# A change to a kernel

A Trainium2 kernel in raw Bass. Each change is traced through the code before it is run; then its result is given, and at the end why.

## The inputs

From the reference program:

~~~python
kernel_name = 'mk_seq_postln_d1_jaxref_r4_b520e2'
~~~

The reference program's inputs, by name, type and shape:

~~~text
L0_attn_x: float32 [2, 2048, 256]
L0_attn_Wq: float32 [256, 256]
L0_attn_Wk: float32 [256, 256]
L0_attn_Wv: float32 [256, 256]
L0_attn_u: float32 [16, 16]
L0_attn_v: float32 [16, 16]
L0_attn_Wo: float32 [256, 256]
L0_attn_bo: float32 [256]
L0_ffn_router_w: float32 [8, 256]
L0_ffn_w1_w: float32 [8, 1024, 256]
L0_ffn_w1_b: float32 [8, 1024]
L0_ffn_w2_w: float32 [8, 256, 1024]
L0_ffn_w2_b: float32 [8, 256]
L0_ffn_wg_w: float32 [8, 1024, 256]
L0_ffn_wg_b: float32 [8, 1024]
~~~

## The kernel

This version passes the check below. Parts that the changes do not touch are left out, as marked.

~~~python
from contextlib import ExitStack
import numpy as np
import concourse.bass as bass
from concourse import mybir
F32 = mybir.dt.float32
F16 = mybir.dt.float16
BF16 = mybir.dt.bfloat16
I32 = mybir.dt.int32
U32 = mybir.dt.uint32
ALU = mybir.AluOpType
ACT = mybir.ActivationFunctionType
AX = mybir.AxisListType.X
P = 128
B, S, C, H = 2, 2048, 256, 16
DK = C // H
CT = C // P
E, F = 8, 1024
FT = F // P
CH = 512
NCH = S // CH
QT = CH // P
KT = S // P
QUAD = 4
NQ = H // QUAD
NIT = B * NQ
NTOK = B * S
NT = NTOK // P
W = S + 8
BLK = 256
NBLK = NTOK * 2 // BLK + E
SCALE = 1.0 / float(DK) ** 0.5
NEG = -1.0e30
EPS = 1e-5
NSPLIT = 3 * 2 * DK
ONE_ROW = NSPLIT
BIG_ROWS = NSPLIT + 1
def constants():
    half = DK // 2
    expo = np.arange(0, DK, 2, dtype=np.float32) / np.float32(DK)
    freq = (np.float32(1.0) / np.power(np.float32(10000.0), expo).astype(np.float32)).astype(np.float64)
    tok = np.arange(S, dtype=np.float64)
    rot = np.zeros((P, 4, S), np.float32)
    for r in range(P):
        d = r % DK
        w = freq[d % half]
        for k, base in ((0, 0.0), (2, float(S))):
            ang = (tok + base) * w
            own = -np.cos(ang) if d < half else np.cos(ang)
            rot[r, k] = own
            rot[r, k + 1] = np.sin(ang)
    ang = tok[None, :] * freq[:, None]
    p = np.concatenate([np.sin(ang), np.cos(ang)], 0)
    hi = p.astype(np.float16)
    lo = (p - hi.astype(np.float64)).astype(np.float16)
    pk = np.stack([hi, lo])
    r, s = np.meshgrid(np.arange(P), np.arange(P), indexing="ij")
    gt, lt, eq = ((np.where(m, 0.0, NEG)) for m in (r > s, r < s, r == s))
    mask = np.concatenate([gt] * 4 + [lt] + [eq] * 4, 1).astype(np.float32)
    ident = np.eye(P, dtype=np.float32)
# ... lines 60 to 66 stand in the diff
        def sem(name):
            return ctx.enter_context(nc.semaphore(name))
        rot = sb("rot", [P, 4, S], F32)
        wq = sb("wq", [P, CT, C], F32)
        wqs = sb("wqs", [P, CT, C], F32)
        wk = sb("wk", [P, CT, C], F32)
        wv = sb("wv", [P, CT, C], F32)
        bias = sb("bias", [P, 3, CT], F32)
        xT = sb("xT", [P, 2, CT, CH], F32)
        stg = sb("stg", [P, 2, 8, CH], F16)
# ... lines 77 to 83 stand in the diff
        x_in = [sem(f"a_x_in{i}") for i in range(2)]
        vst_ready = sem("a_vst_ready")
        qk_ready = sem("a_qk_ready")
        v_ready = sem("a_v_ready")
        first_hi = sem("a_first_hi")
        rot_prod = sem("a_rot_prod")
        rot_sum = sem("a_rot_sum")
        rot_hi = sem("a_rot_hi")
        dve_done = sem("a_dve_done")
        pool_done = sem("a_pool_done")
# ... lines 94 to 103 stand in the diff
        @block.sync
        def _(sp):
            sp.dma_start(xT[:, 0], d["xT"][0]).then_inc(x_in[0], 16)
# ... lines 107 to 113 stand in the diff
                    nxt = b * 4 + (ch + 1) if ch < NCH - 1 else (b * 4 + 4) % 8
                    sp.dma_start(xT[:, (ch + 1) % 2], d["xT"][bass.ds(nxt, 1)].rearrange("a p t n -> p (a t) n")
                                 ).then_inc(x_in[(ch + 1) % 2], 16)
                    for ht in range(CT):
                        st = b * 8 + (2 * ch + ht)
                        row = b * C + ht * P
                        sp.wait_ge(dve_done, st + 1 + 2)
                        sp.wait_ge(pool_done, st + 1 + 2)
                        q = g["qs"].rearrange("k r n -> r k n")
                        sp.dma_start(q[bass.ds(row, P), 0:4, ch * CH + 1:(ch + 1) * CH + 1],
                                     stg[:, ht, 0:4, :]).then_inc(stored[ht], 16)
                        o = 1 if ch == 0 else 0
                        sp.dma_start(q[bass.ds(row, P), 4:6, ch * CH + o:(ch + 1) * CH],
                                     stg[:, ht, 4:6, o:]).then_inc(stored[ht], 16)
                        k = g["ks"].rearrange("k r n -> r k n")
                        sp.dma_start(k[bass.ds(row, P), :, ch * CH:(ch + 1) * CH],
                                     stg[:, ht, 6:8, :]).then_inc(stored[ht], 16)
                        sp.wait_ge(v_copied, st + 1 + 2)
                        for i in range(2):
                            tok = ch * CH + (2 * ht + i) * P
                            for_quads = g["vs"].rearrange("(a t) n -> t a n", t=S)
                            sp.dma_start(for_quads[tok:tok + P, bass.ds(b * NQ, NQ), :],
                                         vst[:, ht, i].rearrange("p (a c) n -> p a (c n)", a=NQ)
                                         ).then_inc(v_stored[ht], 16)
            for s in stored:
                sp.wait_ge(s, OUT * (B * NCH + 1))
            with nc.allow_non_contiguous_dma(reason="one column"):
                q = g["qs"]
                for dst, src in ((0, 0), (1, 1), (2, 2), (3, 3), (4, 2), (5, 3)):
                    sp.dma_start(q[dst, :, 0:1], q[src, :, S:S + 1]).then_inc(misc, 16)
# ... lines 144 to 148 left out
        def _(pe):
            pe.wait_ge(const_in, 16 * NCONST)
            with pe.Fori(0, B) as b:
                for ch in range(NCH):
                    xp = ch % 2
                    pe.wait_ge(x_in[xp], b * 32 + 16 * (ch // 2 + 1))
                    for ht in range(CT):
                        st = b * 8 + (2 * ch + ht)
                        pe.wait_ge(dve_done, st - 1 + 2)
                        pe.wait_ge(first_hi, 2 * (st - 1) + 4)
                        for n, w in enumerate((wq, wqs, wk)):
                            for ct in range(CT):
                                last = nc.tensor.matmul(pq[:, ht, n, :], w[:, ct, ht * P:(ht + 1) * P],
                                                        xT[:, xp, ct, :], start=(ct == 0), stop=(ct == CT - 1))
                        last.then_inc(qk_ready, 1)
                        pe.wait_ge(v_copied, st - 1 + 2)
                        for i in range(2):
                            for ct in range(CT):
                                t = 2 * ht + i
                                last = nc.tensor.matmul(pv[:, ht, i, :], xT[:, xp, ct, t * P:(t + 1) * P],
                                                        wv[:, ct, :], start=(ct == 0), stop=(ct == CT - 1))
# ... lines 170 to 175 stand in the diff
            act.sem_inc(v_copied, 2)
            with act.Fori(0, B) as b:
                for ch in range(NCH):
                    for ht in range(CT):
                        st = b * 8 + (2 * ch + ht)
                        use = b * 4 + ch
                        act.wait_ge(qk_ready, st + 1)
                        act.wait_ge(stored[ht], OUT * use + OUT)
                        nc.scalar.activation(stg[:, ht, 0, :], pq[:, ht, 0, :], ACT.Identity, bias=bias[:, 0, ht:ht + 1]
                                             ).then_inc(first_hi, 1)
                        nc.scalar.activation(stg[:, ht, 6, :], pq[:, ht, 2, :], ACT.Copy).then_inc(first_hi, 1)
                        act.wait_ge(v_ready, st + 1)
                        act.wait_ge(v_stored[ht], VOUT * use + VOUT)
                        nc.scalar.activation(vst[:, ht, :, :, 0:DK],
                                             pv[:, ht].rearrange("p i (h d) -> p i h d", h=H), ACT.Copy
                                             ).then_inc(v_copied, 1)
                        for n in range(2):
                            act.wait_ge(rot_sum, 2 * st + (n + 1))
                            nc.scalar.activation(stg[:, ht, 2 + 2 * n, :], turned[:, ht, n, :], ACT.Copy
                                                 ).then_inc(rot_hi, 1)
# ... lines 196 to 202 stand in the diff
            dve.wait_ge(const_in, 16 * NCONST)
            with dve.Fori(0, B) as b:
                for ch in range(NCH):
                    for ht in range(CT):
# ... lines 207 to 212 stand in the diff
                            if n == 0:
                                dve.wait_ge(first_hi, 2 * st + 1 + 4)
                            nc.vector.scalar_tensor_tensor(
                                out=prod[:, ht, n, :], in0=pq[:, ht, n % 2, :], scalar=bias[:, 1 + n % 2, ht:ht + 1],
                                in1=rot[:, n, cols], op0=ALU.add, op1=ALU.mult).then_inc(rot_prod, 1)
                        dve.wait_ge(first_hi, 2 * st + 2 + 4)
                        dve.wait_ge(stored[ht], OUT * use + OUT)
                        nc.vector.scalar_tensor_tensor(
                            out=stg[:, ht, 1, :], in0=pq[:, ht, 0, :], scalar=bias[:, 0, ht:ht + 1],
                            in1=stg[:, ht, 0, :], op0=ALU.add, op1=ALU.subtract)
                        nc.vector.tensor_tensor(stg[:, ht, 7, :], pq[:, ht, 2, :], stg[:, ht, 6, :], ALU.subtract
                                                ).then_inc(dve_done, 1)
        @block.gpsimd
        def _(pool):
            pool.sem_inc(pool_done, 2)
            for s in stored:
# ... lines 229 to 238 stand in the diff
                        st = b * 8 + (2 * ch + ht)
                        for n in range(2):
                            pool.wait_ge(rot_prod, 4 * st + (n + 3))
                            nc.gpsimd.tensor_tensor(turned[:, ht, n, :], prod[:, ht, 2 * n, :],
                                                    prod[:, ht, 2 * n + 1, :], ALU.add).then_inc(rot_sum, 1)
                        for n in range(2):
                            pool.wait_ge(rot_hi, 2 * st + (n + 1))
# ... lines 246 to 253 stand in the diff
        def sem(name):
            return ctx.enter_context(nc.semaphore(name))
        NMAX = QUAD * QT * 5
        SLOTS = NMAX + 2
        STEPS = KT + 2
        TILES = 2 * STEPS
        NM = 3
# ... lines 261 to 275 stand in the diff
        summed = sb("summed", [P, CH], F32)
        rsum = sb("rsum", [P, QT, QUAD], F32)
# ... lines 278 to 286 stand in the diff
        kexp_in = [sem(f"b_kexp_in{i}") for i in range(4)]
        scores = sem("b_scores")
        exped = sem("b_exped")
        pv_done = sem("b_pv_done")
        evacuated = sem("b_evacuated")
        slot_full = sem("b_slot_full")
# ... lines 293 to 295 left out
        LOW, HIGH, SUP = range(3)
# ... lines 297 to 308 left out
            (2, k) for k in range(TURN_LAG, LEAD)]
        def number(n, pos, last):
            if last == "before":
                return pos
            if last and n == NIT * NCH - 1:
                return len(BEFORE) + SLOTS * (n - 1) + len(entries(True, False)) + pos
# ... lines 315 to 320 stand in the diff
                row = it * 4 * DK
                k = 0
                for cls in range(3):
                    for part3, half in ((0, 0), (1, 0), (2, 1)):
                        base = 32 * part3
                        src = g["qs"][half, bass.ds(row, 4 * DK), c * CH:(c + 1) * CH]
                        sp.dma_start(qop[base:base + DK, c, cls], src.rearrange("(h r) n -> r h n", h=QUAD)
                                     ).then_inc(q_in[c], 16)
                        kind = 2 * (1 if cls == LOW else 2) + half
                        if cls != SUP:
                            src = g["qs"][kind, bass.ds(row, 4 * DK), c * CH:(c + 1) * CH]
                            sp.dma_start(qop[base + DK:base + 2 * DK, c, cls], src.rearrange("(h r) n -> r h n", h=QUAD)
                                         ).then_inc(q_in[c], 16)
                        elif c == 0:
                            src = g["qs"][2 + half, bass.ds(row, 4 * DK), 0:1]
# ... lines 336 to 373 stand in the diff
                    n = it * NCH + c
# ... lines 375 to 397 stand in the diff
        @block.tensor
        def _(pe):
            def max_tile(c, i, k, bank):
                h, qt = divmod(i, QT)
                T = c * QT + qt
                q = lambda cls: qop[0:NSPLIT, c, cls, h, qt * P:(qt + 1) * P]
                if k < 4:
                    others = [t for t in range(KT) if t != T][4 * k:4 * k + 4]
                    col = 0
                    while others:
# ... lines 408 to 412 left out
                        last = nc.tensor.matmul(bank[:, col:col + width], q(cls), kmax[0:NSPLIT, h, run[0] * P:run[0] * P + width],
                                                start=True, stop=True, skip_group_check=True)
                        col += width
                else:
                    for n, cls in enumerate((LOW, HIGH, SUP)):
                        nc.tensor.matmul(bank[:, n * P:(n + 1) * P], q(cls), kmax[0:NSPLIT, h, T * P:(T + 1) * P],
                                         start=(n == 0), stop=False, skip_group_check=True)
                    last = nc.tensor.matmul(bank[:, 0:3 * P], identb[:, :], mask[:, 3 * P:6 * P],
                                            start=False, stop=True, skip_group_check=True)
                last.then_inc(slot_full, 1)
            def score_tile(c, t, pair, buf):
                for j in range(2):
                    h = 2 * pair + j
                    out = sc_ps[:, buf, j, :]
                    q = lambda cls, a, b: qop[0:BIG_ROWS, c, cls, h, a:b]
                    k = lambda kt: kexp[0:BIG_ROWS, h, kt * P:(kt + 1) * P]
                    if t < KT:
                        split = min(max(t - c * QT, 0), QT) * P
                        if t >= (c + 1) * QT:
                            split = CH
# ... lines 433 to 436 left out
                        if split < CH:
                            last = nc.tensor.matmul(out[:, split:CH], k(t), q(LOW, split, CH), start=True,
                                                    stop=not on_diag, skip_group_check=True)
                        if on_diag:
                            last = nc.tensor.matmul(out[:, split:split + P], identb[:, :], mask[:, 4 * P:5 * P],
                                                    start=False, stop=True, skip_group_check=True)
                    else:
                        cls, m = (HIGH, 0) if t == KT else (SUP, 5)
# ... lines 445 to 447 left out
                        last = nc.tensor.matmul(out[:, :], identb[:, :], mask[:, m * P:(m + 4) * P],
                                                start=False, stop=True, skip_group_check=True)
                last.then_inc(scores, 1)
            def values(c, t):
                for n in ([None] if t < KT else range(QT)):
                    for h in range(QUAD):
                        kt = t if t < KT else c * QT + n
                        cols = slice(0, CH) if t < KT else slice(n * P, (n + 1) * P)
                        last = nc.tensor.matmul(acc[32 * h:32 * h + 32, cols], vals[:, kt, h, :],
                                                prob[:, (2 * t + h // 2) % NP, h % 2, cols],
# ... lines 458 to 463 left out
            def needs_q(it, c):
                pe.wait_ge(q_in[c], (it + 1) * 16 * q_total[c])
            def emit(it, c, n, pos, entry, last):
                if entry == "maxima":
                    pe.wait_ge(max_done, n + 2)
                    bank = take_bank(n, pos, last)
# ... lines 470 to 475 stand in the diff
                    mm.then_inc(slot_full, 1)
                else:
                    off, k = entry
                    nit, nc_ = it + (c + off) // NCH, (c + off) % NCH
                    if k == 0:
                        needs_q(nit, nc_)
                    if nc_ == 0 and k % (QT * 5) == 0:
                        pe.wait_ge(kmax_in[k // (QT * 5)], (nit + 1) * 16 * 3)
                    max_tile(nc_, k // 5, k % 5, take_bank(n, pos, last))
            def first_scores(it, c, n):
                pe.wait_ge(m_in[c], (it + 1) * 16 * 3)
                pe.wait_ge(kexp_in[0], (it + 1) * 16 * 4)
# ... lines 488 to 496 stand in the diff
            def turn(it, last):
                for c in range(NCH):
                    n = it * NCH + c
                    nit, nc_ = (it, c + 1) if c < NCH - 1 else (it + 1, 0)
                    more = not (last and c == NCH - 1)
                    seq = body_entries(c, last)
# ... lines 503 to 512 left out
                    for t in range(1, STEPS + 1):
                        if t < STEPS:
                            if t < KT and t % 4 == 0:
                                pe.wait_ge(kexp_in[t // 4], (it + 1) * 16 * 4)
# ... lines 517 to 530 left out
            turn(NIT - 1, True)
            pe.wait_ge(evacuated, NIT * NCH + 2)
            pe.wait_ge(slot_free, number(NIT * NCH - 1, 1, True) + NM)
            for qt in range(QT):
                mm = nc.tensor.transpose(mx_ps[:, 0, qt * P:(qt + 1) * P], summed[:, qt * P:(qt + 1) * P], ident[:, :])
            mm.then_inc(slot_full, 1)
        @block.scalar
# ... lines 538 to 543 stand in the diff
                    if pair == 0:
                        act.wait_ge(pv_done, n * STEPS + t - 1 + 2)
                    nc.scalar.activation(prob[:, (2 * t + pair) % NP, :, :], sc_ps[:, pair, :, :], ACT.Exp, scale=SCALE
                                         ).then_inc(exped, 1)
            exp_step(0, 0, 0)
            def turn(it, last):
                for c in range(NCH):
# ... lines 551 to 554 left out
                        exp_step((c + 1) % NCH, n + 1, 0)
                    act.wait_ge(pv_done, (n + 1) * STEPS + 2)
                    seq = body_entries(c, last)
                    act.wait_ge(slot_full, number(n, seq.index("output"), last) + 1)
                    nc.scalar.activation(summed[:, :], acc[:, :], ACT.Copy).then_inc(evacuated, 1)
            with act.Fori(0, NIT - 1) as it:
                turn(it, False)
# ... lines 562 to 573 stand in the diff
                dve.wait_ge(slot_full, num + 1)
                bank = mx_ps[:, bank_no, :].rearrange("p (a h d) -> p a h d", a=QT, d=32)
                nc.vector.reciprocal(rsum[:, :, :], bank[:, :, :, DK]).then_inc(own, 1)
                dve.wait_ge(own, links)
                nc.vector.tensor_tensor(
                    heads_out[:, c_, :, bass.ds(turn_, 1), :].rearrange("p a o (h d) -> p a (o h) d", d=DK),
                    bank[:, :, :, 0:DK], rsum[:, :, :].unsqueeze(3).to_broadcast([P, QT, QUAD, DK]), ALU.mult
                    ).then_inc(slot_free, 1)
            def drain(it, c, n, seq, last):
                for pos, entry in enumerate(seq):
# ... lines 584 to 588 left out
                    if entry == "maxima":
                        nc.vector.tensor_copy(nmaxT[:, (c + 1) % 2, :], mx_ps[0:QUAD * QT, pos % NM, 0:P]
# ... lines 591 to 595 left out
                    width = CH if k % 5 < 3 else 3 * P
# ... lines 597 to 602 left out
            def turn(it, last):
                for c in range(NCH):
                    drain(it, c, it * NCH + c, body_entries(c, last), last)
            with dve.Fori(0, NIT - 1) as it:
                turn(it, False)
            turn(NIT - 1, True)
            divide_output(NIT, 0, 0, number(NIT * NCH - 1, 1, True))
# ... lines 610 to 617 stand in the diff
    return [((0, 1), (0, 1), S - 1), ((1, P), (0, 1), 0), ((0, P), (1, QT), P - 1)]
def rows_of(t, run, start):
    (a, z), (q0, q1), _ = run
    n = (z - a) * (q1 - q0)
    return t[bass.ds(start, n)].rearrange("(q p) n -> p q n", q=q1 - q0)
def stage_norm(nc, d, g, heads_out, x1, logits):
    with ExitStack() as ctx:
        def sb(name, shape, dt):
            return ctx.enter_context(nc.sbuf_tensor(name, shape, dt))
        def sem(name):
            return ctx.enter_context(nc.semaphore(name))
        GROUPS = B * NCH
        LAG = 2
        wo = sb("wo", [P, CT, C], F32)
        rw = sb("rw", [P, CT, E], F32)
        bo = sb("bo", [P, C], F32)
        ident = sb("identc", [P, P], F32)
        xres = sb("xres", [P, 2, QT, C], F32)
        xbias = sb("xbias", [P, 2, QT, C], F32)
        headsT = sb("headsT", [P, 2, QT, CT, P], F32)
        res = sb("res", [P, 2, QT, C], F32)
# ... lines 639 to 644 left out
        y_ps = ctx.enter_context(nc.psum_tensor("y_ps", [P, QT, C], F32))
        n_ps = ctx.enter_context(nc.psum_tensor("n_ps", [P, QT, CT, P], F32))
        l_ps = ctx.enter_context(nc.psum_tensor("l_ps", [P, CH], F32))
        const_in = sem("c_const_in")
# ... lines 649 to 664 left out
        def _(sp):
            sp.dma_start(ident[:, :], d["c_ident"]).then_inc(const_in, 16)
            sp.dma_start(wo[:, :, :], d["Wo"].rearrange("(t p) n -> p t n", p=P)).then_inc(const_in, 16)
            sp.dma_start(bo[:, :], d["bo"].to_broadcast([P, C])).then_inc(const_in, 16)
            sp.dma_start(rw[:, :, :], d["rw"].rearrange("(t p) n -> p t n", p=P)).then_inc(const_in, 16)
            for m in range(GROUPS):
# ... lines 671 to 673 left out
                for run in place_rows(c):
                    (a, z), (q0, q1), row = run
                    sp.dma_start(xres[a:z, m % 2, q0:q1], rows_of(d["x"], run, b * S + row)).then_inc(x_in[m % 2], 16)
        @block.gpsimd
        def _(pool):
            pool.wait_ge(const_in, 64)
            for m in range(GROUPS):
# ... lines 681 to 684 left out
                nc.gpsimd.tensor_tensor(xbias[:, m % 2], xres[:, m % 2],
                                        bo[:, :].unsqueeze(1).to_broadcast([P, QT, C]), ALU.add).then_inc(biased, 1)
        @block.tensor
        def _(pe):
            pe.wait_ge(const_in, 64)
            for m in range(GROUPS + LAG):
                r = m - LAG
                if m < GROUPS:
# ... lines 693 to 695 left out
                    for qt in range(QT):
                        for ct in range(CT):
                            at = (1 + b * NQ + 2 * ct)
                            two = heads_out[:, c, qt, at:at + 2, :].rearrange("p a n -> p (a n)")
                            last = nc.tensor.transpose(t_ps[:, qt, ct, :], two, ident[:, :])
                    last.then_inc(headsT_ps, 1)
                if r >= 0:
# ... lines 703 to 705 left out
                    for qt in range(QT):
                        for ct in range(CT):
                            last = nc.tensor.transpose(n_ps[:, qt, ct, :], x1[:, r * QT + qt, ct * P:(ct + 1) * P], ident[:, :])
# ... lines 709 to 770 left out
def load_weights(eng, d, w, e, par):
    for n, name in enumerate(("wg", "w1")):
        eng.dma_start(w["raw"][:, par, n].rearrange("p (t f) -> p t f", t=CT),
                      d[name][bass.ds(e, 1)].rearrange("a (t p) f -> p (a t) f", p=P)).then_inc(w["in"][par], 16)
    eng.dma_start(w["raw"][:, par, 2].rearrange("p (t n) -> p t n", t=FT),
                  d["w2"][bass.ds(e, 1)].rearrange("a (t p) n -> p (a t) n", p=P)).then_inc(w["in"][par], 16)
def stage_route(nc, d, g, w, x1, logits, gates, slots, bounds):
    with ExitStack() as ctx:
        def sb(name, shape, dt):
            return ctx.enter_context(nc.sbuf_tensor(name, shape, dt))
        def sem(name):
            return ctx.enter_context(nc.semaphore(name))
        full = [P, NT, E]
        order = sb("order", full, F32)
        before = sb("before", [P, P], F32)
# ... lines 786 to 790 left out
        both = sb("both", full, F32)
# ... lines 792 to 800 left out
        const_in = sem("d_const_in")
# ... lines 802 to 810 left out
        def _(sp):
            sp.dma_start(order[:, :, :].rearrange("p t e -> p (t e)"), d["c_order"]).then_inc(const_in, 16)
            sp.dma_start(before[:, :], d["c_before"]).then_inc(const_in, 16)
        @block.scalar
        def _(act):
# ... lines 816 to 820 left out
            for n in range(3):
                last = nc.scalar.activation(w["half"][:, 0, n, 0, :], w["raw"][:, 0, n, :], ACT.Copy)
# ... lines 823 to 830 left out
        def _(dve):
# ... lines 832 to 836 left out
            def wide(ap):
                return ap.unsqueeze(2).to_broadcast(full)
# ... lines 839 to 846 left out
            dve.wait_ge(const_in, 32)
# ... lines 848 to 866 left out
            link(V.tensor_scalar(need[:, :], run[:, a, NT - 1], float(BLK - 1), None, ALU.add))
            link(V.tensor_copy(needi[:, :], need[:, :]))
            link(V.tensor_single_scalar(needi[:, :], needi[:, :], BLK.bit_length() - 1, ALU.arith_shift_right))
# ... lines 870 to 882 left out
            link(V.scalar_tensor_tensor(out=rank[:, :, :], in0=need[:, :].unsqueeze(1).to_broadcast(full),
                                        scalar=float(BLK), in1=rank[:, :, :], op0=ALU.mult, op1=ALU.add))
# ... lines 885 to 890 left out
            for n in range(3):
                last = V.tensor_tensor(w["half"][:, 0, n, 1, :], w["raw"][:, 0, n, :], w["half"][:, 0, n, 0, :], ALU.subtract)
            last.then_inc(w["low"], 1)
        @block.gpsimd
        def _(pool):
            for k in range(2):
                pool.wait_ge(placed, k + 1)
                for t in range(NT):
                    pool.indirect_dma_start(out=g["xs"], out_offset=bass.IndirectOffsetOnAxis(ap=slots[:, k, t:t + 1], axis=0),
                                            in_=x1[:, t, :], in_offset=None).then_inc(sent, 16)
            pool.wait_ge(sent, 16 * 2 * NT)
def stage_experts(nc, d, g, w, bounds):
    with ExitStack() as ctx:
        def sb(name, shape, dt):
            return ctx.enter_context(nc.sbuf_tensor(name, shape, dt))
        def sem(name):
            return ctx.enter_context(nc.semaphore(name))
        raw, wh, w_in, w_high, w_low = w["raw"], w["half"], w["in"], w["high"], w["low"]
        ball = sb("ball", [P, 2, E, FT], F32)
        bcur = sb("bcur", [P, 2, 2, FT], F32)
        b2 = sb("b2", [P, E, C], F32)
        ident = sb("idente", [P, P], F32)
        xin = sb("xin", [P, 2, C], F32)
        xh = sb("xh", [P, 2, CT, BLK], F16)
        act_out = sb("act_out", [P, 4, BLK], F32)
        hid = sb("hid", [P, 4, BLK], F32)
        hh = sb("hh", [P, FT, 2, BLK], F16)
        yout = sb("yout", [P, 2, C], F32)
        gu = ctx.enter_context(nc.psum_tensor("gu", [P, 4, 2, BLK], F32))
        y_ps = ctx.enter_context(nc.psum_tensor("ye_ps", [P, 2, C], F32))
        x_ps = ctx.enter_context(nc.psum_tensor("xe_ps", [P, CT, BLK], F32))
        const_in = sem("e_const_in")
# ... lines 923 to 939 left out
        def span(eng, e):
            lo = eng.value_load(bounds[0:1, bass.ds(e, 1)], min_val=0, max_val=NBLK - 1)
            hi = eng.value_load(bounds[0:1, bass.ds(e + E, 1)], min_val=1, max_val=NBLK)
            return lo, hi
        @block.sync
        def _(sp):
            def load_x(blk):
                sp.dma_start(xin[:, :, :], g["xs"][bass.ds(blk * BLK, BLK)].rearrange("(i p) n -> p i n", p=P)
                             ).then_inc(x_in, 16)
            sp.dma_start(ident[:, :], d["c_ident"]).then_inc(const_in, 16)
            load_x(0)
            sp.dma_start(ball[:, 0], d["bg"]).then_inc(const_in, 16)
            sp.dma_start(ball[:, 1], d["b1"]).then_inc(const_in, 16)
            sp.dma_start(b2[:, :, :].rearrange("p e n -> p (e n)"), d["b2"].to_broadcast([P, E * C])).then_inc(const_in, 16)
            sp.wait_ge(x_turned, 1)
            load_x(1)
            with sp.Fori(0, E // 2) as pair:
                for par in range(2):
                    lo, hi = span(sp, pair * 2 + par)
                    with sp.Fori(lo, hi) as blk:
# ... lines 960 to 962 left out
                        sp.dma_start(g["ys"][bass.ds(blk * BLK, BLK)].rearrange("(i p) n -> p i n", p=P), yout[:, :, :]
# ... lines 964 to 970 left out
        def _(pe):
            def turn_x(blk):
                pe.wait_ge(x_in, blk * 16 + 16)
                pe.wait_ge(x_low, blk + 1)
                for i in range(2):
                    for ct in range(CT):
                        last = nc.tensor.transpose(x_ps[:, ct, i * P:(i + 1) * P], xin[:, i, ct * P:(ct + 1) * P], ident[:, :])
# ... lines 978 to 990 left out
            def down_product(blk, f, par):
# ... lines 992 to 994 left out
                for i in range(2):
                    for k, (wp, hp) in enumerate(PARTS):
                        last = nc.tensor.matmul(y_ps[:, i, :], hh[:, f, hp, i * P:(i + 1) * P],
                                                wh[:, par, 2, wp, f * C:(f + 1) * C],
# ... lines 999 to 1001 left out
            pe.wait_ge(const_in, 64)
# ... lines 1003 to 1060 left out
        def _(dve):
# ... lines 1062 to 1069 left out
            dve.wait_ge(const_in, 64)
            turned_low(0)
            with dve.Fori(0, E // 2) as pair:
                for par in range(2):
                    e = pair * 2 + par
                    lo, hi = span(dve, e)
                    nc.vector.tensor_copy(bcur[:, par], ball[:, :, bass.ds(e, 1), :].rearrange("p k a f -> p k (a f)")
# ... lines 1077 to 1079 left out
                    with dve.Fori(lo, hi) as blk:
# ... lines 1081 to 1093 left out
                        nc.vector.tensor_tensor(yout[:, :, :], y_ps[:, :, :],
                                                b2[:, bass.ds(e, 1), :].to_broadcast([P, 2, C]), ALU.add).then_inc(y_ready, 1)
def stage_combine(nc, d, g, x1, gates, slots, out):
    with ExitStack() as ctx:
        def sb(name, shape, dt):
            return ctx.enter_context(nc.sbuf_tensor(name, shape, dt))
        def sem(name):
            return ctx.enter_context(nc.semaphore(name))
        ya = sb("ya", [P, NT, C], F32)
        yb = sb("yb", [P, NT, C], F32)
# ... lines 1104 to 1115 left out
        def _(pool):
            for t in range(NT):
                for k, y in enumerate((ya, yb)):
                    pool.indirect_dma_start(out=y[:, t, :], out_offset=None, in_=g["ys"],
                                            in_offset=bass.IndirectOffsetOnAxis(ap=slots[:, k, t:t + 1], axis=0)
                                            ).then_inc(got[t // QT], 16)
        @block.vector
        def _(dve):
            for m in range(B * NCH):
                tiles = range(m * QT, (m + 1) * QT)
                some = slice(m * QT, (m + 1) * QT)
# ... lines 1127 to 1151 left out
        def _(act):
            for m in range(B * NCH):
                some = slice(m * QT, (m + 1) * QT)
# ... lines 1155 to 1157 left out
        def _(sp):
            n = 0
            for m in range(B * NCH):
                b, c = divmod(m, NCH)
                sp.wait_ge(normed, m + 1)
                for run in place_rows(c):
                    (a, z), (q0, q1), row = run
                    sp.dma_start(rows_of(out, run, b * S + row), ya[a:z, m * QT + q0:m * QT + q1, :]).then_inc(out_done, 16)
                    n += 1
            sp.wait_ge(out_done, 16 * n)
def build(nc, d, out):
    g = scratch(nc)
# ... lines 1170 to 1183 stand in the diff
                "raw": inner.enter_context(nc.sbuf_tensor("raw", [P, 2, 3, CT * F], F32)),
                "half": inner.enter_context(nc.sbuf_tensor("half", [P, 2, 3, 2, CT * F], F16)),
                "in": [inner.enter_context(nc.semaphore(f"w_in{i}")) for i in range(2)],
                "high": inner.enter_context(nc.semaphore("w_high")),
                "low": inner.enter_context(nc.semaphore("w_low")),
            }
# ... lines 1190 to 1192 left out
def layouts(i):
    swap = np.arange(C).reshape(H, 2, DK // 2)[:, ::-1].reshape(C)
    x = np.ascontiguousarray(i["L0_attn_x"]).reshape(NTOK, C)
    cols = lambda a: a.reshape(CT, P).T
    u, v = i["L0_attn_u"].reshape(C), i["L0_attn_v"].reshape(C)
    out = {
        "x": x,
        "xT": x.reshape(B * NCH, CH, CT, P).transpose(0, 3, 2, 1),
        "Wq": i["L0_attn_Wq"], "Wqs": i["L0_attn_Wq"][:, swap], "Wk": i["L0_attn_Wk"], "Wv": i["L0_attn_Wv"],
        "Wo": i["L0_attn_Wo"], "bo": i["L0_attn_bo"].reshape(1, C),
        "uv": np.stack([cols(u), cols(v), cols(v[swap])], 1),
# ... lines 1204 to 1207 left out
        "b2": i["L0_ffn_w2_b"].reshape(1, E * C),
# ... lines 1209 to 1211 left out
def scratch(nc, kind="Internal"):
    shapes = {"qs": ((6, B * C, W), F16), "ks": ((2, B * C, S), F16), "vs": ((B * NQ * S, P), F32),
              "xs": (((NBLK + 2) * BLK, C), F32), "ys": ((NBLK * BLK, C), F32)}
    return {k: nc.dram_tensor(f"scratch_{k}", s, dt, kind=kind).ap() for k, (s, dt) in shapes.items()}
def kernel(**inputs):
# ... lines 1217 to 1220 left out
    d = {k[3:]: nc.dram_tensor(k, a.shape, mybir.dt.from_np(a.dtype), kind="ExternalInput").ap() for k, a in arrays.items()}
    out = nc.dram_tensor("out", (NTOK, C), F32, kind="ExternalOutput").ap()
    build(nc, d, out)
    r = run_bass_kernel_spmd(nc, [arrays], core_ids=[0])
    return r.results[0]["out"].reshape(B, S, C)
~~~

## The check

Each version is built for the chip and then run in the instruction-level simulator with its race detector on. The run must end, and the outputs must be finite and agree with the reference within bounds. A version can fail by a data race, a semaphore race, a deadlock, NaN or inf, wrong values, a read of memory that it has not written, or a refusal by the build. The simulator fills memory that was never written with NaN and refuses most reads of bytes that still belong to an earlier tile.

## Change 1, to the kernel above

~~~diff
--- before.py
+++ after.py
@@ -60,7 +60,7 @@
     before = (r < s).astype(np.float32)
     order = np.tile(np.arange(E, 0, -1, dtype=np.float32), (P, NT))
     return {"c_rot": rot, "c_pk": pk, "c_mask": mask, "c_ident": ident, "c_before": before, "c_order": order}
-def stage_project(nc, d, g):
+def stage_project(nc, d, g, ops):
     with ExitStack() as ctx:
         def sb(name, shape, dt):
             return ctx.enter_context(nc.sbuf_tensor(name, shape, dt))
@@ -77,7 +77,6 @@
         vst = sb("vst", [P, 2, 2, H, 32], F32)
         prod = sb("prod", [P, 2, 4, CH], F32)
         turned = sb("turned", [P, 2, 2, CH], F32)
-        zero = sb("zero", [P, 4 * C], F32)
         pq = ctx.enter_context(nc.psum_tensor("pq", [P, 2, 3, CH], F32))
         pv = ctx.enter_context(nc.psum_tensor("pv", [P, 2, 2, C], F32))
         const_in = sem("a_const_in")
@@ -94,10 +93,11 @@
         v_copied = sem("a_v_copied")
         stored = [sem(f"a_stored{i}") for i in range(2)]
         v_stored = [sem(f"a_v_stored{i}") for i in range(2)]
-        zeroed = sem("a_zeroed")
-        zeros_out = sem("a_zeros_out")
+        rot_in = [sem(f"a_rot_in{i}") for i in range(NCH)]
+        ops_in = sem("a_ops_in")
+        ops_set = sem("a_ops_set")
         misc = sem("a_misc")
-        NCONST = 6
+        NCONST = 5
         OUT = 3 * 16
         VOUT = 2 * 16
         block = ctx.enter_context(nc.Block())
@@ -107,7 +107,9 @@
             for t, s in ((wq, "Wq"), (wqs, "Wqs"), (wk, "Wk"), (wv, "Wv")):
                 sp.dma_start(t[:, :, :], d[s].rearrange("(t p) n -> p t n", p=P)).then_inc(const_in, 16)
             sp.dma_start(bias[:, :, :], d["uv"]).then_inc(const_in, 16)
-            sp.dma_start(rot[:, :, :], d["c_rot"]).then_inc(const_in, 16)
+            for ch in range(NCH):
+                cols = slice(ch * CH, (ch + 1) * CH)
+                sp.dma_start(rot[:, :, cols], d["c_rot"][:, :, cols]).then_inc(rot_in[ch], 16)
             with sp.Fori(0, B) as b:
                 for ch in range(NCH):
                     sp.wait_ge(v_ready, b * 8 + 2 * ch + 1)
@@ -170,6 +172,12 @@
                         last.then_inc(v_ready, 1)
         @block.scalar
         def _(act):
+            act.dma_start(ops["ident"][:, :], d["c_ident"]).then_inc(ops_in, 16)
+            act.dma_start(ops["maskf"][:, :], d["c_mask"]).then_inc(ops_in, 16)
+            for t in (ops["kmax"], ops["kexp"]):
+                for part3, half in ((0, 0), (1, 1), (2, 0)):
+                    act.dma_start(t[32 * part3 + DK:32 * part3 + 2 * DK], d["c_pk"][half:half + 1].rearrange("a r n -> r a n")
+                                  .to_broadcast([DK, QUAD, S])).then_inc(ops_in, 16)
             act.wait_ge(const_in, 16 * NCONST)
             act.wait_ge(vst_ready, 2)
             act.sem_inc(first_hi, 4)
@@ -196,7 +204,6 @@
         @block.vector
         def _(dve):
             nc.vector.memset(vst[:, :, :, :, :], 0.0).then_inc(vst_ready, 1)
-            nc.vector.memset(zero[:, :], 0.0).then_inc(zeroed, 1)
             dve.wait_ge(vst_ready, 1)
             nc.vector.memset(vst[:, :, :, :, DK:DK + 1], 1.0).then_inc(vst_ready, 1)
             dve.sem_inc(dve_done, 2)
@@ -207,6 +214,8 @@
                         st = b * 8 + (2 * ch + ht)
                         use = b * 4 + ch
                         cols = slice(ch * CH, (ch + 1) * CH)
+                        if ht == 0:
+                            dve.wait_ge(rot_in[ch], 16)
                         dve.wait_ge(qk_ready, st + 1)
                         dve.wait_ge(pool_done, st - 1 + 2)
                         for n in (1, 3, 0, 2):
@@ -229,10 +238,10 @@
                 pool.sem_inc(s, OUT)
             for s in v_stored:
                 pool.sem_inc(s, VOUT)
-            pool.wait_ge(zeroed, 1)
-            for t, r0 in ((g["xs"], 0), (g["ys"], NTOK * 2)):
-                for r in range(r0, t.shape[0], P * 4):
-                    pool.dma_start(t[r:r + P * 4].rearrange("(p a) n -> p (a n)", p=P), zero[:, :]).then_inc(zeros_out, 16)
+            nc.gpsimd.memset(ops["kexp"][ONE_ROW:ONE_ROW + 1], 1.0).then_inc(ops_set, 1)
+            pool.wait_ge(ops_in, 16 * 8)
+            nc.gpsimd.tensor_copy(ops["mask"][:, :], ops["maskf"][:, :]).then_inc(ops_set, 1)
+            nc.gpsimd.tensor_copy(ops["identb"][:, :], ops["ident"][:, :]).then_inc(ops_set, 1)
             with pool.Fori(0, B) as b:
                 for ch in range(NCH):
                     for ht in range(CT):
@@ -246,8 +255,8 @@
                             last = nc.gpsimd.tensor_tensor(stg[:, ht, 3 + 2 * n, :], turned[:, ht, n, :],
                                                            stg[:, ht, 2 + 2 * n, :], ALU.subtract)
                         last.then_inc(pool_done, 1)
-            pool.wait_ge(zeros_out, 16 * (((NBLK + 2) * BLK + NBLK * BLK - NTOK * 2) // (P * 4)))
-def stage_attention(nc, d, g, heads_out):
+            pool.wait_ge(ops_set, 3)
+def stage_attention(nc, d, g, ops, heads_out):
     with ExitStack() as ctx:
         def sb(name, shape, dt):
             return ctx.enter_context(nc.sbuf_tensor(name, shape, dt))
@@ -261,15 +270,11 @@
         LEAD, TURN_LAG, OUT_AT = 25, 5, 3
         assert len(range(NMAX)) + 2 == SLOTS and (NMAX + LEAD) % NM == (SLOTS - 1) % NM
         NP = 4
-        kmax = sb("kmax", [P, QUAD, S], F16)
-        kexp = sb("kexp", [P, QUAD, S], F16)
+        kmax, kexp, ident, identb, mask = (ops[k] for k in ("kmax", "kexp", "ident", "identb", "mask"))
         qop = sb("qop", [P, NCH, 3, QUAD, CH], F16)
         vals = sb("vals", [P, KT, QUAD, 32], F32)
         prob = sb("prob", [P, NP, 2, CH], F32)
-        ident = sb("ident", [P, P], F32)
-        identb = sb("identb", [P, P], BF16)
-        maskf = sb("maskf", [P, 9 * P], F32)
-        mask = sb("mask", [P, 9 * P], BF16)
+        zero = sb("zero", [P, 4 * C], F32)
         part = sb("part", [P, QUAD * QT, 5], F32)
         nmax = sb("nmax", [P, QUAD * QT], F32)
         nmaxT = sb("nmaxT", [QUAD * QT, 2, P], F16)
@@ -278,9 +283,9 @@
         sc_ps = ctx.enter_context(nc.psum_tensor("sc_ps", [P, 2, 2, CH], F32))
         mx_ps = ctx.enter_context(nc.psum_tensor("mx_ps", [P, NM, CH], F32))
         acc = ctx.enter_context(nc.psum_tensor("acc", [P, CH], F32))
-        const_in = sem("b_const_in")
-        const_cast = sem("b_const_cast")
         cleared = sem("b_cleared")
+        filled = sem("b_filled")
+        zeros_out = sem("b_zeros_out")
         q_in = [sem(f"b_q_in{i}") for i in range(NCH)]
         m_in = [sem(f"b_m_in{i}") for i in range(NCH)]
         kmax_in = [sem(f"b_kmax_in{i}") for i in range(QUAD)]
@@ -315,6 +320,19 @@
             return len(BEFORE) + SLOTS * n + pos
         def body_entries(c, last):
             return entries(not (last and c == NCH - 1), not (last and c >= NCH - 2))
+        def load_kmax(eng, it, h):
+            for part3, half in ((0, 0), (1, 1), (2, 0)):
+                eng.dma_start(kmax[32 * part3:32 * part3 + DK, h], g["ks"][half, bass.ds(it * 4 * DK + h * DK, DK)]
+                             ).then_inc(kmax_in[h], 16)
+        def load_kexp(eng, it, s):
+            cols = slice(s * CH, (s + 1) * CH)
+            for part3, half in ((0, 0), (1, 1), (2, 0)):
+                src = g["ks"][half, bass.ds(it * 4 * DK, 4 * DK), cols]
+                eng.dma_start(kexp[32 * part3:32 * part3 + DK, :, cols], src.rearrange("(h r) n -> r h n", h=QUAD)
+                             ).then_inc(kexp_in[s], 16)
+            eng.dma_start(vals[:, 4 * s:4 * s + 4].rearrange("p k h d -> p k (h d)"),
+                         g["vs"][bass.ds(it * S + s * CH, CH)].rearrange("(k p) n -> p k n", p=P)
+                         ).then_inc(kexp_in[s], 16)
         @block.sync
         def _(sp):
             def load_q(it, c):
@@ -336,38 +354,14 @@
                             with nc.allow_non_contiguous_dma(reason="place 0 alone"):
                                 sp.dma_start(qop[base + DK:base + 2 * DK, c, cls, :, 0:1],
                                              src.rearrange("(h r) n -> r h n", h=QUAD)).then_inc(q_in[c], 16)
-            def load_kmax(it, h):
-                for part3, half in ((0, 0), (1, 1), (2, 0)):
-                    sp.dma_start(kmax[32 * part3:32 * part3 + DK, h], g["ks"][half, bass.ds(it * 4 * DK + h * DK, DK)]
-                                 ).then_inc(kmax_in[h], 16)
-            def load_kexp(it, s):
-                cols = slice(s * CH, (s + 1) * CH)
-                for part3, half in ((0, 0), (1, 1), (2, 0)):
-                    src = g["ks"][half, bass.ds(it * 4 * DK, 4 * DK), cols]
-                    sp.dma_start(kexp[32 * part3:32 * part3 + DK, :, cols], src.rearrange("(h r) n -> r h n", h=QUAD)
-                                 ).then_inc(kexp_in[s], 16)
-                sp.dma_start(vals[:, 4 * s:4 * s + 4].rearrange("p k h d -> p k (h d)"),
-                             g["vs"][bass.ds(it * S + s * CH, CH)].rearrange("(k p) n -> p k n", p=P)
-                             ).then_inc(kexp_in[s], 16)
             def send_max(c, turned):
                 sp.wait_ge(slot_free, turned + 1 + NM)
                 for cls in range(3):
                     sp.dma_start(qop[ONE_ROW:ONE_ROW + 1, c, cls].rearrange("o h (q n) -> o (h q) n", q=QT),
                                  nmaxT[:, c % 2, :]).then_inc(m_in[c], 16)
-            sp.dma_start(ident[:, :], d["c_ident"]).then_inc(const_in, 16)
-            sp.dma_start(maskf[:, :], d["c_mask"]).then_inc(const_in, 16)
-            sp.wait_ge(cleared, 4)
-            for t in (kmax, kexp):
-                for h in range(QUAD):
-                    for part3, half in ((0, 0), (1, 1), (2, 0)):
-                        sp.dma_start(t[32 * part3 + DK:32 * part3 + 2 * DK, h], d["c_pk"][half]).then_inc(const_in, 16)
-            load_q(0, 0)
-            for h in range(QUAD):
-                load_kmax(0, h)
-            for s in range(4):
-                load_kexp(0, s)
-            load_q(0, 1)
-            load_q(0, 2)
+            for c in range(3):
+                sp.wait_ge(cleared, c + 1)
+                load_q(0, c)
             send_max(0, BEFORE.index("maxima"))
             def turn(it, last):
                 for c in range(NCH):
@@ -375,23 +369,25 @@
                     seq = body_entries(c, last)
                     if c < 1 or not last:
                         sp.wait_ge(evacuated, n + 2)
+                        if c == 0:
+                            sp.wait_ge(cleared, NCH)
                         load_q(it + (c + 3) // NCH, (c + 3) % NCH)
                     if c == 2 and not last:
                         for h in (1, 2, 3):
                             sp.wait_ge(slot_full, number(n, seq.index((1, (h + 1) * QT * 5 - 1)), last) + 1)
-                            load_kmax(it + 1, h)
+                            load_kmax(sp, it + 1, h)
                     if c == 3 and not last:
                         for s in range(3):
                             sp.wait_ge(pv_done, n * STEPS + 4 * s + 4 + 2)
-                            load_kexp(it + 1, s)
+                            load_kexp(sp, it + 1, s)
                     if "maxima" in seq:
                         send_max((c + 1) % NCH, number(n, seq.index("maxima"), last))
                     if c == 1 and not last:
                         sp.wait_ge(slot_full, number(n, seq.index((2, QT * 5 - 1)), last) + 1)
-                        load_kmax(it + 1, 0)
+                        load_kmax(sp, it + 1, 0)
                     if c == 3 and not last:
                         sp.wait_ge(pv_done, n * STEPS + STEPS + 2)
-                        load_kexp(it + 1, 3)
+                        load_kexp(sp, it + 1, 3)
             with sp.Fori(0, NIT - 1) as it:
                 turn(it, False)
             turn(NIT - 1, True)
@@ -470,6 +466,7 @@
                     nc.tensor.transpose(bank[0:QUAD * QT, 0:P], nmax[:, :], ident[:, :]).then_inc(slot_full, 1)
                 elif entry == "output":
                     pe.wait_ge(evacuated, n + 2)
+                    pe.wait_ge(filled, 1)
                     bank = take_bank(n, pos, last)
                     for qt in range(QT):
                         mm = nc.tensor.transpose(bank[:, qt * P:(qt + 1) * P], summed[:, qt * P:(qt + 1) * P], ident[:, :])
@@ -488,9 +485,6 @@
                 for pair in range(2):
                     pe.wait_ge(exped, n * TILES + pair + 1)
                     score_tile(c, 0, pair, pair)
-            pe.wait_ge(const_in, 16 * (2 + 2 * QUAD * 3))
-            pe.wait_ge(const_cast, 2)
-            pe.wait_ge(cleared, 4)
             for pos, entry in enumerate(BEFORE):
                 emit(-1, NCH - 1, -1, pos, entry, "before")
             first_scores(0, 0, 0)
@@ -538,6 +532,10 @@
         def _(act):
             act.sem_inc(exped, 2)
             act.sem_inc(evacuated, 2)
+            for h in range(QUAD):
+                load_kmax(act, 0, h)
+            for s in range(4):
+                load_kexp(act, 0, s)
             def exp_step(c, n, t):
                 for pair in range(2):
                     act.wait_ge(scores, n * TILES + 2 * t + pair + 1)
@@ -562,12 +560,8 @@
             turn(NIT - 1, True)
         @block.vector
         def _(dve):
-            nc.vector.memset(summed[:, :], 1.0).then_inc(cleared, 1)
-            nc.vector.memset(kexp[ONE_ROW:ONE_ROW + 1], 1.0).then_inc(cleared, 1)
             dve.sem_inc(slot_free, NM)
-            dve.wait_ge(const_in, 16 * (2 + 2 * QUAD * 3))
-            nc.vector.tensor_copy(mask[:, :], maskf[:, :]).then_inc(const_cast, 1)
-            nc.vector.tensor_copy(identb[:, :], ident[:, :]).then_inc(const_cast, 1)
+            nc.vector.memset(summed[:, :], 1.0).then_inc(filled, 1)
             def divide_output(it, c, bank_no, num):
                 links = it * NCH + c + 1
                 turn_, c_ = (it + 1, c - 1) if c else (it, NCH - 1)
@@ -610,8 +604,16 @@
         @block.gpsimd
         def _(pool):
             pool.sem_inc(pv_done, 2)
-            nc.gpsimd.memset(qop[0:NSPLIT, 0:2, SUP], 0.0).then_inc(cleared, 1)
-            nc.gpsimd.memset(qop[0:NSPLIT, 2:4, SUP], 0.0).then_inc(cleared, 1)
+            for c in range(NCH):
+                nc.gpsimd.memset(qop[0:NSPLIT, c, SUP], 0.0).then_inc(cleared, 1)
+            nc.gpsimd.memset(zero[:, :], 0.0).then_inc(cleared, 1)
+            pool.wait_ge(cleared, NCH + 1)
+            zeros = 0
+            for t, r0 in ((g["xs"], 0), (g["ys"], NTOK * 2)):
+                for r in range(r0, t.shape[0], P * 4):
+                    pool.dma_start(t[r:r + P * 4].rearrange("(p a) n -> p (a n)", p=P), zero[:, :]).then_inc(zeros_out, 16)
+                    zeros += 1
+            pool.wait_ge(zeros_out, 16 * zeros)
 def place_rows(c):
     if c:
         return [((0, P), (0, QT), c * CH - 1)]
@@ -1170,14 +1172,19 @@
     with ExitStack() as ctx:
         def sb(name, shape, dt):
             return ctx.enter_context(nc.sbuf_tensor(name, shape, dt))
+        ops = {
+            "kmax": sb("kmax", [P, QUAD, S], F16), "kexp": sb("kexp", [P, QUAD, S], F16),
+            "ident": sb("ident", [P, P], F32), "identb": sb("identb", [P, P], BF16),
+            "maskf": sb("maskf", [P, 9 * P], F32), "mask": sb("mask", [P, 9 * P], BF16),
+        }
+        stage_project(nc, d, g, ops)
         x1 = sb("x1", [P, NT, C], F32)
         logits = sb("logits", [P, NT, E], F32)
         gates = sb("gates", [P, 2, NT], F32)
         slots = sb("slots", [P, 2, NT], U32)
         bounds = sb("bounds", [P, 2 * E], I32)
         with nc.sbuf_tensor("heads_out", [P, NCH, QT, NIT + 1, QUAD * DK], F32) as heads_out:
-            stage_project(nc, d, g)
-            stage_attention(nc, d, g, heads_out)
+            stage_attention(nc, d, g, ops, heads_out)
             stage_norm(nc, d, g, heads_out, x1, logits)
         with ExitStack() as inner:
             w = {
~~~

### Trace

1. The diff, hunk by hunk.
- `stage_project` takes `ops` and loses `zero`, `zeroed`, `zeros_out`. It gains `rot_in[0..3]`, `ops_in`, `ops_set`; `NCONST` goes from 6 to 5.
- Sync: `rot` loads as four column chunks on `rot_in[ch]`.
- Scalar: eight DMAs on `ops_in` (`ident`, `maskf`, six broadcasts of `c_pk` into `kmax` and `kexp`).
- Vector: the `zero` memset goes; `rot_in[ch]` is awaited at `ht == 0`.
- Pool: the zero fill goes; the `kexp[ONE_ROW]` memset and two casts arrive on `ops_set`; the last wait is `ops_set >= 3`.
- `stage_attention`: `kmax`, `kexp`, `ident`, `identb`, `mask` come from `ops`; `zero`, `filled`, `zeros_out` are new; `const_in`, `const_cast` go.
- `load_kmax` and `load_kexp` take an engine; those of `it = 0` move to the scalar queue.
- Sync: `load_q(0, c)` stands behind `cleared >= c + 1`; `cleared >= NCH` at `c == 0` of a turn.
- PE: `filled >= 1` before "output"; three opening waits go.
- Vector: only the `summed` memset stays, on `filled`.
- Pool: four `qop` memsets, the `zero` memset, the zero fill of `xs` and `ys`.
- `build`: `ops` is allocated in the outer stack; `stage_project` runs before `x1` and `heads_out` exist.

2. Does `const_in` still meet its waits? `wq`, `wqs`, `wk`, `wv`, `bias` make 5 DMAs, 80 = 16 × 5, the full count. `rot_in[ch]` carries one DMA each and is awaited at 16 before `in1=rot[:, n, cols]` for ch = 0 to 3. At b = 1 the value is still 16 and the waits pass.

3. Is `ops_in` counted right? 2 + 2 × 3 = 8 DMAs, 128 = `16 * 8`, awaited at the full value only. The broadcasts write partitions 16–31, 48–63, 80–95. The source `[1,16,S]` becomes `[16,1,S]`, then `[16,4,S]` in F16, matching the destination, with no cast. The Trainium skill, in "DMA: Bandwidth & Descriptors", allows a source to repeat. The pool memset writes partition 96, disjoint from those rows. The casts read `maskf` and `ident` behind the wait; all operands are in SBUF, legal for GpSimd. `ops_set` reaches 3, so the closing wait is met.

4. What ordered the removed PE and vector waits? `const_in` covered `ident` and the `c_pk` rows, `const_cast` covered `mask` and `identb`, `cleared >= 4` covered `summed`, `kexp[96]` and `qop[..., SUP]`. All `ops` writes counted on `ops_in` and `ops_set` now complete inside the project block, since pool waits `ops_in >= 128` and then `ops_set >= 3`. They cross the block boundary as `g["qs"]` and `g["ks"]` do, which `load_q` and `load_kmax` read with no semaphore of their own. The scalar-issued loads write rows 0–15, 32–47, 64–79, three increments per `kmax_in[h]` (48) and four per `kexp_in[s]` (64), matching the PE waits at `nit = 0`.

5. The `cleared` count. One engine increments it, with memsets of chunks 0, 1, 2, 3, then `zero`: values 1 to 5. By the Trainium skill's "GPSIMD Engine Reference", each core takes its share of the instructions in turn and an instruction completes when all eight are done, so `cleared >= c + 1` means chunk c is cleared. `load_q(0, c)` overwrites SUP rows after that wait; `load_q(0, 3)` at `c == 0` stands behind `cleared >= 4`. PE reads `qop[0:96, c, SUP]` after `needs_q`, hence after the memset of chunk c by way of sync. The page warns that consecutive Pool instructions are no barrier; the memsets touch disjoint bytes and the DMAs from `zero` wait for 5.

6. The zero fill. NBLK = 8192 / 256 + 8 = 40. `xs` has 42 × 256 = 10752 rows, 21 DMAs of 512; `ys` rows 8192 to 10240 give 4. The old constant was (10752 + 10240 − 8192) / 512 = 25, the same. The wait for 400 stands in the attention block, before the route stage scatters into `xs`.

7. Is `summed` ordered against both users? PE's "output" transpose reads it behind `filled >= 1`. The scalar write `activation(summed, acc)` at n = 0 waits `slot_full >= number(n, seq.index("output")) + 1`, incremented by that same transpose group, so memset, read and overwrite form a chain. Whether `body_entries(0, False)` holds "output" is shown by the `seq.index("output")` call itself.

8. Space in the project stage, per partition. `rot` 32768, four weights 8192, `bias` 24, `xT` 8192, `stg` 16384, `vst` 8192, `prod` 16384, `turned` 8192: 98328. `ops`: 16384 × 2 + 512 + 256 + 4608 + 2304 = 40448. The total of 138776 is far under the limit.

9. Space in the attention stage. `ops` 40448 was there before. `qop` 4 × 3 × 4 × 512 × 2 = 49152, `vals` 8192, `prob` 16384, `part` 320, `nmax` 64, `nmaxT` 512, `summed` 2048, `rsum` 64, new `zero` 4096: 80832. Outer: `x1` 32768, `logits` 1024, `gates` 256, `slots` 256, `bounds` 64 = 34368; `heads_out` 4 × 4 × 9 × 64 × 4 = 36864. The total is 192512, which fits in about 208 KiB. The norm stage swaps 80832 for buffers of which about 35000 are printed; some lines are left out.

10. How long does `ops` live? `sb` in `build` enters the outer `ctx`, so the 40448 bytes stay until `build` ends, where they were formerly freed with the attention stage. The route and expert stages hold `raw` = 2 × 3 × 2048 × 4 = 49152 and `half` = 2 × 3 × 2 × 2048 × 2 = 49152, together 98304.
Expert buffers: `ball` 512, `bcur` 128, `b2` 8192, `idente` 512, `xin` 2048, `xh` 2048, `act_out` 4096, `hid` 4096, `hh` 8192, `yout` 2048 = 31872; the list is printed whole up to the PSUM tensors.
Before: 34368 + 98304 + 31872 = 164544. After: 204992.
The Trainium skill's "SBUF — State Buffer" gives 224 KiB less 16 KiB of scratch, about 208 KiB. The margin is about 7,800 bytes, so the stage fits, with room for padding.

11. The route stage holds 34368 + 40448 + 98304 = 173120 and leaves about 39,700 bytes. Its printed tiles are `order` 1024, `before` 512, `both` 1024; about 14 allocation lines are left out, so the total cannot be formed. The combine stage adds `ya` and `yb`, 65536. Outside the `inner` stack that gives 140352 plus hidden tiles. Inside it, the old total would already have been 198208 and the new one would overflow; the call site in lines 1190 to 1192 is left out, and `stage_combine` takes no `w`.

12. Weighing. No printed line shows an unordered access, a miscount or an overflow. The tightest point is the expert stage at 204992 of about 212,800 bytes, with the placing of `stage_combine` unseen. The riskiest new access is PE's read of `qop[0:NSPLIT, c, SUP]` without its own `cleared` wait, closed by `sp.wait_ge(cleared, c + 1)` ahead of the loads that raise `q_in[c]`. A pass is the likelier result; a refusal for space is the main alternative.

Verdict before the run: it passes the check (chance of passing: 66 in 100).

### Result

The version failed with a data race.

~~~text
RaceCondition: Serialization hazard (Pool instruction with Q7 core 0 writing SBUF partitions 96-111 then Pool instruction with Q7 core 6 writing SBUF partitions 96-111): the earlier instruction is Pool instruction #5 and engine Pool is only synchronized with Pool instructions through #4 when the current instruction issues; two Q7 cores both reading, or both writing, the same 16 SBUF partitions at the same time can corrupt data and hang the Pool engine (seen on trn2 hardware). Make the Pool engine wait for the earlier instruction's completion before it issues the current one.
Earlier instruction:
I-963 :  PL Memset out=[dt.float16@kexp_set+786432:[[8192, 1], [1, 8192]]] mode=Const constant=15360  update:S[a_ops_set]++1
Current instruction:
I-965 :  PL TensorCopy wait:S[a_ops_in]>=128 out=[dt.bfloat16@mask_set:[[1152, 128], [1, 1152]]] in=[dt.float32@maskf_set:[[1152, 128], [1, 1152]]]  update:S[a_ops_set]++1
~~~

## Trying a fix

The message sets two Pool writes against each other. The earlier, I-963, is the memset of `kexp[ONE_ROW:ONE_ROW + 1]`: ONE_ROW = 3 * 2 * 16 = 96, one partition. Q7 cores are counted from the operand's start partition, so core 0 does it. The current one, I-965, casts `maskf` into `mask` from partition 0, so core 6 serves partitions 96-111. Its only wait is `ops_in` >= 128, which DMAs alone raise; nothing waits for the memset, and program order does not order the cores. Step 3 compared the memset only with the DMA rows. Change 1 brought both instructions to Pool. The repair makes Pool wait for `ops_set` >= 1 before the first cast; that also covers the second cast and the loop. The other printed Pool compute operands start at partition 0, so each core keeps its partitions.

~~~diff
--- before.py
+++ after.py
@@ -240,4 +240,5 @@
                 pool.sem_inc(s, VOUT)
             nc.gpsimd.memset(ops["kexp"][ONE_ROW:ONE_ROW + 1], 1.0).then_inc(ops_set, 1)
+            pool.wait_ge(ops_set, 1)
             pool.wait_ge(ops_in, 16 * 8)
             nc.gpsimd.tensor_copy(ops["mask"][:, :], ops["maskf"][:, :]).then_inc(ops_set, 1)
~~~

At the new wait only the memset can have raised `ops_set`; both casts follow the wait, so their increments are ordered after it and the total stays 3. No cycle arises, since the memset waits for nothing. No buffer is added, and the build has already accepted the space. The remaining risk is a fault hidden behind this early one, in the `cleared` counts, the moved loads or the zero fill; their printed waits look sufficient. Chance of passing: 87 in 100.

The patched version passed the check.

The run confirms that the added wait clears the reported hazard, and that no second fault that the check finds stood behind it; the patched version was not run on a chip. The patch cures the fault and keeps every part of the change, giving up only overlap between the memset and later Pool work. "nothing waits for the memset" is too wide: the closing `pool.wait_ge(ops_set, 3)` does, after the casts. No other printed place needs mending.

## Why change 1 failed

The deciding rule comes from the message: two Q7 cores must not both write, or both read, the same 16 partitions at once, even at different bytes. Before the change this memset and both casts ran on `nc.vector`, where no Q7 core is involved. The message reports corruption and hangs on trn2; this kernel was not run on a chip.

The trace in hindsight. Step 3 missed the pair: "The pool memset writes partition 96, disjoint from those rows. The casts read `maskf` and `ident` behind the wait". Both sentences hold, but the step never compared the memset with the next Pool instruction.

The diff printed the signs. The memset moved from `nc.vector` to `nc.gpsimd`, it starts at `ONE_ROW` and not at partition 0, and the first wait on `ops_set` is the closing one. Step 5 cited the warning about consecutive Pool instructions but applied it only to the attention memsets, which start at partition 0 and stand in the patched version too. Its conclusion there holds, but its ground, "the memsets touch disjoint bytes", is not enough by itself: the memset of `kexp` and the cast into `mask` touch disjoint bytes too. What makes the attention memsets safe is that they all start at partition 0, so that each core keeps its own partitions.

Step 12's "No printed line shows an unordered access" is therefore false, and PE's read of `qop` was not the riskiest new access. The semaphore counts and space sums of steps 2 to 11 recount correctly; the printed norm buffers, which step 9 gives as about 35000, come to 36416. The feared refusal for space did not occur, and the patched version has the same allocations.

To carry over. When an instruction moves to GpSimd, count the cores from the start partition of each operand, and compare it with the Pool instructions before and after it. Where two different cores would both read, or both write, the same 16 partitions, even in different tensors, Pool must have waited for the earlier instruction's completion before it issues the later one. A wait on a semaphore that only unrelated DMAs raise does not supply that order.
